# A change to a kernel

A Trainium2 kernel in Tile for eight cores. Each change is traced through the code before it is run; then its result is given, and at the end why.

## The inputs

From the reference program:

~~~python
kernel_name = 'mk_seq_preln_d1_jaxref_r4_bbcf32'
~~~

The reference program's inputs, by name, type and shape, before any split over the cores:

~~~text
L0_attn_x: bfloat16 [2, 2048, 512]
L0_attn_wq_w: bfloat16 [512, 512]
L0_attn_wq_b: bfloat16 [512]
L0_attn_wk_w: bfloat16 [512, 512]
L0_attn_wk_b: bfloat16 [512]
L0_attn_wkl_w: bfloat16 [512, 128]
L0_attn_wkl_b: bfloat16 [128]
L0_attn_wv_w: bfloat16 [512, 512]
L0_attn_wv_b: bfloat16 [512]
L0_attn_wvl_w: bfloat16 [512, 128]
L0_attn_wvl_b: bfloat16 [128]
L0_attn_upk_w: bfloat16 [16, 128, 32]
L0_attn_upk_b: bfloat16 [16, 32]
L0_attn_upv_w: bfloat16 [16, 128, 32]
L0_attn_upv_b: bfloat16 [16, 32]
L0_attn_wo_w: bfloat16 [512, 512]
L0_attn_wo_b: bfloat16 [512]
L0_ffn_gate_w: bfloat16 [8, 512]
L0_ffn_w_gate: bfloat16 [8, 512, 352]
L0_ffn_w_up: bfloat16 [8, 512, 352]
L0_ffn_w_down: bfloat16 [8, 352, 512]
L0_ffn_sw_gate: bfloat16 [512, 352]
L0_ffn_sw_up: bfloat16 [512, 352]
L0_ffn_sw_down: bfloat16 [352, 512]
~~~

## The kernel

This version passes the check below. Lines that stand in the diff are not repeated here, as marked.

~~~python
import concourse.bass as bass
import concourse.tile as tile
from concourse import mybir
from concourse.kernels.custom_comms.mesh import (
    tile_mesh_allgather_device,
    tile_mesh_alltoall_device,
)
F32 = mybir.dt.float32
F16 = mybir.dt.float16
BF16 = mybir.dt.bfloat16
ACT = mybir.ActivationFunctionType
ALU = mybir.AluOpType
AX = mybir.AxisListType
GROUPS = [list(range(8))]
NEG = -3.0e38
MASKV = -1.0e30
def input_shard_spec():
    hd = ("core_b", "hbm")
    return {
        "L0_attn_wq_w": (None, hd),
        "L0_attn_wq_b": (hd,),
        "L0_attn_upk_w": (hd, None, None),
        "L0_attn_upv_w": (hd, None, None),
        "L0_attn_upv_b": (hd, None),
    }
def kernel(tc, ins, outs):
    nc = tc.nc
    out = outs[0]
    A = lambda n: ins["L0_attn_" + n]
    Fi = lambda n: ins["L0_ffn_" + n]
# ... lines 31 to 36 stand in the diff
    with contextlib.ExitStack() as es:
# ... lines 38 to 72 stand in the diff
        for dc in range(4):
            nc.sync.dma_start(out=gw[:, dc, :], in_=Fi("gate_w")[:, dc * 128:(dc + 1) * 128].rearrange("e p -> p e"))
        xres = big.tile([128, 4, D], BF16, name="xres")
        for b in range(2):
            for j in range(4):
                nc.sync.dma_start(out=xres[64 * b:64 * b + 64, j, :],
                                  in_=xflat[bass.ds(pid * 64 + b * S + j * 512, 64), :])
        wob = cst.tile([128, D], BF16, name="wob")
        nc.sync.dma_start(out=wob[:], in_=A("wo_b")[:].unsqueeze(0).to_broadcast([128, D]))
        wg = big.tile([128, 4, NF], BF16, name="wg")
        wu = big.tile([128, 4, NF], BF16, name="wu")
        wd = big.tile([128, NCH, D], BF16, name="wd")
        for (t, rn, sn) in ((wg, "w_gate", "sw_gate"), (wu, "w_up", "sw_up")):
            for dc in range(4):
                nc.sync.dma_start(out=t[:, dc, 0:2816].rearrange("p (e f) -> p e f", e=8),
                                  in_=Fi(rn)[:, dc * 128:(dc + 1) * 128, :].rearrange("e p f -> p e f"))
            nc.sync.dma_start(out=t[:, :, 2816:3168], in_=Fi(sn)[:, :].rearrange("(c p) f -> p c f", p=128))
        nc.sync.dma_start(out=wd[:, 0:22, :],
                          in_=Fi("w_down")[:, :, :].rearrange("e f d -> (e f) d").rearrange("(c p) d -> p c d", p=128))
# ... lines 92 to 275 stand in the diff
            nc.gpsimd.tensor_tensor(out=xbs[j // 2][:, j % 2, :], in0=xres[:, j, :], in1=wob[:], op=ALU.add)
        for j in range(4):
            px = ps1.tile([128, 512], F32, name="px", tag="p1")
            av = at[j][:].rearrange("p (b g) t -> p g b t", b=2)
            for g in range(4):
# ... lines 281 to 296 stand in the diff
            nc.vector.max(out=v8[:], in_=lg[:])
            msk = wk_pool.tile([128, 8], F32, name="msk")
            nc.vector.tensor_scalar(msk[:], lg[:], v8[:, 1:2], None, op0=ALU.is_ge)
            nv = wk_pool.tile([128, 1], F32, name="nv")
            nc.vector.tensor_scalar(nv[:], v8[:, 0:1], -1.0, None, op0=ALU.mult)
            ex = wk_pool.tile([128, 8], F32, name="ex")
            nc.scalar.activation(ex[:], lg[:], ACT.Exp, bias=nv[:], scale=1.0)
            em = wk_pool.tile([128, 8], F32, name="em")
            sm = wk_pool.tile([128, 1], F32, name="sm")
            nc.vector.tensor_tensor(out=em[:], in0=ex[:], in1=msk[:], op=ALU.mult)
            nc.vector.tensor_reduce(out=sm[:], in_=em[:], axis=AX.X, op=ALU.add)
            rsm = wk_pool.tile([128, 1], F32, name="rsm")
            nc.vector.reciprocal(rsm[:], sm[:])
            gt = wk_pool.tile([128, 128], F16, name="gt")
            nc.gpsimd.memset(gt[:], 0.0)
            nc.vector.tensor_scalar(gt[:, 0:8], em[:], rsm[:], None, op0=ALU.mult)
            nc.vector.memset(gt[:, 8:9], 1.0)
            pg = ps1.tile([128, 128], F16, name="pg", tag="p1")
# ... lines 315 to 322 stand in the diff
            cs = slice(c * 128, c * 128 + m)
# ... lines 324 to 330 stand in the diff
                G = ps1.tile([128, 512], F32, name="G", tag="p1")
                nc.tensor.matmul(G[:m, :], lhsT=sel[:, cs], rhs=gT[:], start=True, stop=True)
                tt = wk_pool.tile([128, 512], F16, name="tt")
                nc.vector.tensor_tensor(out=tt[:m, :], in0=gu[:m, 1, :], in1=sg[:m, :], op=ALU.mult)
                nc.vector.tensor_tensor(out=hc(c)[0][:m, hc(c)[1], :], in0=G[:m, :], in1=tt[:m, :], op=ALU.mult)
# ... lines 336 to 347 stand in the diff
                tile_mesh_allgather_device(tc, ev[:], yo[:, fs], "R p f -> S p R f", replica_groups=GROUPS)
                for b in range(2):
                    nc.sync.dma_start(out=out[b, j * 512:(j + 1) * 512, fs].rearrange("(r t) d -> t r d", t=64),
                                      in_=ev[64 * b:64 * b + 64, :, :])
~~~

## The check

Each version is built for the chip and then run in the instruction-level simulator with its race detector on. The run must end, and the outputs must be finite and agree with the reference within bounds. A version can fail by a data race, a semaphore race, a deadlock, NaN or inf, wrong values, a read of memory that it has not written, or a refusal by the build. The simulator fills memory that was never written with NaN and refuses most reads of bytes that still belong to an earlier tile. Tile gives a tile its slot at its first write; tiles of one tag take their slots in the order in which the code first writes them, while other ready work may be reordered; a deadlock over slots is found when the kernel is built. The race detector takes semaphore waits and drains, with what follows from them, as order. Queue order serves between TensorE's matmuls and transposes, except in the row-tile case below; on another engine it does not order a compute instruction's write after an earlier compute instruction's read, whatever the distance. It also counts as data races, when nothing orders them, two engines on one PSUM bank and 32-partition quadrant, reads included; two matmuls from different row tiles of one tiling mode into one bank and quadrant; and two Pool instructions in which different Q7 cores both read or both write the same 16 partitions, the cores being counted from each operand's start partition. A wait on an engine's compute instruction covers its earlier compute instructions. Most reads of SBUF or PSUM bytes last written under another tensor's name are refused, padding included.

## Change 1, to the kernel above

~~~diff
--- before.py
+++ after.py
@@ -31,6 +31,7 @@
     x = A("x")
     S, D, NF = 2048, 512, 3168
     NCH = 25
+    SC = 32.0 ** -0.5
     pid = nc.partition_id()
     xflat = x[:, :, :].rearrange("b s d -> (b s) d")
     import contextlib
@@ -38,35 +39,44 @@
         cst = es.enter_context(tc.sbuf_pool(name="cst", bufs=1))
         wk_pool = es.enter_context(tc.sbuf_pool(name="wk", bufs=2))
         big = es.enter_context(tc.sbuf_pool(name="big", bufs=1))
-        ppool = es.enter_context(tc.sbuf_pool(name="pp", bufs=2))
-        ps1 = es.enter_context(tc.psum_pool(name="ps1", bufs=2))
+        ppool = es.enter_context(tc.sbuf_pool(name="pp", bufs=4))
+        ps1 = es.enter_context(tc.psum_pool(name="ps1", bufs=3))
         ps2 = es.enter_context(tc.psum_pool(name="ps2", bufs=2))
         psO = es.enter_context(tc.psum_pool(name="psO", bufs=1))
-        xt = big.tile([128, 16, D], BF16, name="xt")
-        for c in range(4):
-            src = xflat[bass.ds((pid // 4) * S + c * 512, 512), :]
-            eng = nc.sync if c % 2 == 0 else nc.scalar
-            eng.dma_start(out=xt[:, 4 * c:4 * c + 4, :], in_=src.rearrange("(t p) d -> p t d", p=128))
-        wq = cst.tile([128, 4, 128], BF16, name="wq")
-        nc.scalar.dma_start(out=wq[:], in_=A("wq_w")[:, :].rearrange("(c p) o -> p c o", p=128))
-        bq = cst.tile([128, 1], BF16, name="bq")
-        nc.scalar.dma_start(out=bq[:], in_=A("wq_b")[:].unsqueeze(1))
         wlat = {}
         for n in ("k", "v"):
             wT = big.tile([128, 4, D], BF16, name="w%sT" % n, tag="ev", bufs=4)
             wn = big.tile([128, 4, D], BF16, name="w%sn" % n, tag="ev", bufs=4)
-            nc.sync.dma_start(out=wn[:], in_=A("w%s_w" % n)[:, :].rearrange("(c p) o -> p c o", p=128))
             wl = cst.tile([128, 4, 128], BF16, name="w%sl" % n)
-            nc.scalar.dma_start(out=wl[:], in_=A("w%sl_w" % n)[:, :].rearrange("(c p) o -> p c o", p=128))
             up = cst.tile([128, 4, 32], BF16, name="up%s" % n)
-            nc.scalar.dma_start(out=up[:], in_=A("up%s_w" % n)[:, :, :].rearrange("h l e -> l h e"))
             wlat[n] = (wn, wT, wl, up)
+        xt = big.tile([128, 16, D], BF16, name="xt")
+        wq = cst.tile([128, 4, 128], BF16, name="wq")
+        bq = cst.tile([128, 2], BF16, name="bq")
         bv = cst.tile([128, 4], BF16, name="bv")
-        nc.scalar.dma_start(out=bv[:], in_=A("wv_b")[:].rearrange("(c p) -> p c", p=128))
         bvl = cst.tile([128, 1], BF16, name="bvl")
-        nc.scalar.dma_start(out=bvl[:], in_=A("wvl_b")[:].unsqueeze(1))
         upvb = cst.tile([128, 1], BF16, name="upvb")
-        nc.scalar.dma_start(out=upvb[:], in_=A("upv_b")[:, :].rearrange("h e -> (h e)").unsqueeze(1))
+        def xload(eng, c):
+            src = xflat[bass.ds((pid // 4) * S + c * 512, 512), :]
+            eng.dma_start(out=xt[:, 4 * c:4 * c + 4, :], in_=src.rearrange("(t p) d -> p t d", p=128))
+        nc.sync.dma_start(out=wlat["k"][0][:], in_=A("wk_w")[:, :].rearrange("(c p) o -> p c o", p=128))
+        nc.scalar.dma_start(out=wlat["k"][2][:], in_=A("wkl_w")[:, :].rearrange("(c p) o -> p c o", p=128))
+        nc.scalar.dma_start(out=wlat["k"][3][:], in_=A("upk_w")[:, :, :].rearrange("h l e -> l h e"))
+        nc.gpsimd.memset(bq[:], 0.0)
+        xload(nc.sync, 0)
+        nc.scalar.dma_start(out=wq[:], in_=A("wq_w")[:, :].rearrange("(c p) o -> p c o", p=128))
+        nc.scalar.dma_start(out=wlat["v"][0][:], in_=A("wv_w")[:, :].rearrange("(c p) o -> p c o", p=128))
+        xload(nc.sync, 1)
+        for s in range(2):
+            nc.scalar.dma_start(out=bq[64 * s:64 * s + 32, :],
+                                in_=A("wq_b")[:].rearrange("(pr s e) -> s e pr", s=2, e=32)[s])
+        nc.scalar.dma_start(out=wlat["v"][2][:], in_=A("wvl_w")[:, :].rearrange("(c p) o -> p c o", p=128))
+        nc.scalar.dma_start(out=wlat["v"][3][:], in_=A("upv_w")[:, :, :].rearrange("h l e -> l h e"))
+        xload(nc.sync, 2)
+        xload(nc.sync, 3)
+        nc.sync.dma_start(out=bv[:], in_=A("wv_b")[:].rearrange("(c p) -> p c", p=128))
+        nc.sync.dma_start(out=bvl[:], in_=A("wvl_b")[:].unsqueeze(1))
+        nc.sync.dma_start(out=upvb[:], in_=A("upv_b")[:, :].rearrange("h e -> (h e)").unsqueeze(1))
         wo = cst.tile([128, 4, D], BF16, name="wo")
         nc.sync.dma_start(out=wo[:], in_=A("wo_w")[:, :].rearrange("(c p) o -> p c o", p=128))
         gw = cst.tile([128, 4, 8], BF16, name="gw")
@@ -92,184 +102,311 @@
         nc.sync.dma_start(out=wd[:, 22:24, :], in_=Fi("sw_down")[0:256, :].rearrange("(c p) d -> p c d", p=128))
         nc.sync.dma_start(out=wd[0:96, 24, :], in_=Fi("sw_down")[256:352, :])
         ident = cst.tile([128, 128], F16, name="ident")
+        identb = cst.tile([128, 128], BF16, name="identb")
         nc.gpsimd.memset(ident[:], 1.0)
         nc.gpsimd.affine_select(out=ident[:], in_=ident[:], pattern=[[1, 128]], base=0, channel_multiplier=-1,
                                 compare_op=ALU.is_equal, fill=0.0)
-        identb = cst.tile([128, 128], BF16, name="identb")
         nc.gpsimd.tensor_copy(out=identb[:], in_=ident[:])
         ones = cst.tile([128, 32], BF16, name="ones")
         nc.gpsimd.memset(ones[:], 1.0)
-        orow = cst.tile([128, 128], BF16, name="orow")
-        nc.gpsimd.memset(orow[:], 0.0)
-        for h in range(4):
-            nc.vector.memset(orow[32 * h:32 * h + 1, :], 1.0)
-        mask = cst.tile([128, 512], F32, name="mask")
-        nc.gpsimd.memset(mask[:], 0.0)
-        nc.gpsimd.affine_select(out=mask[:, 384:512], in_=mask[:, 384:512], pattern=[[-1, 128]], base=0,
-                                channel_multiplier=1, compare_op=ALU.is_ge, fill=MASKV)
-        mE = cst.tile([128, 4, 128], BF16, name="mE")
-        mM = cst.tile([128, 4, 128], BF16, name="mM")
-        nc.gpsimd.memset(mE[:], 0.0)
-        nc.gpsimd.memset(mM[:], 0.0)
-        for h in range(4):
-            hs = slice(32 * h, 32 * h + 32)
-            nc.gpsimd.affine_select(out=mE[hs], in_=mE[hs], pattern=[[-32, 4], [1, 128]], base=0, channel_multiplier=-1,
+        mhalf = cst.tile([128, 4], F32, name="mhalf")
+        nc.gpsimd.memset(mhalf[:], -0.5)
+        arow = cst.tile([128, 1], F32, name="arow")
+        nc.gpsimd.memset(arow[:], 0.0)
+        for s in range(2):
+            nc.gpsimd.memset(arow[64 * s + 32:64 * s + 33, :], 1.0)
+        mE = cst.tile([128, 2, 128], BF16, name="mE")
+        m1 = cst.tile([128, 2, 128], BF16, name="m1")
+        m2 = cst.tile([128, 2, 128], BF16, name="m2")
+        for t in (mE, m1, m2):
+            nc.gpsimd.memset(t[:], 0.0)
+        for s in range(2):
+            hs = slice(64 * s, 64 * s + 64)
+            nc.gpsimd.affine_select(out=mE[hs], in_=mE[hs], pattern=[[-64, 2], [1, 128]], base=0, channel_multiplier=-1,
                                     compare_op=ALU.not_equal, fill=1.0)
-            nc.gpsimd.affine_select(out=mM[hs], in_=mM[hs], pattern=[[-32, 4], [1, 128]], base=0, channel_multiplier=-1,
+            nc.gpsimd.affine_select(out=m2[hs], in_=m2[hs], pattern=[[-64, 2], [1, 128]], base=0, channel_multiplier=-1,
                                     compare_op=ALU.is_ge, fill=MASKV)
-        negm = []
-        for t in range(4):
-            nm = cst.tile([128, 128], BF16, name="negm%d" % t)
+            nc.gpsimd.affine_select(out=m1[hs], in_=m1[hs], pattern=[[64, 2], [-1, 128]], base=0, channel_multiplier=1,
+                                    compare_op=ALU.is_ge, fill=MASKV)
+        ngm = []
+        for t in range(2):
+            nm = cst.tile([128, 2, 2, 128], F16, name="ngm%d" % t)
             nc.gpsimd.memset(nm[:], 0.0)
-            negm.append(nm)
+            ngm.append(nm)
+        wqp = cst.tile([128, 4, 2, 128], BF16, name="wqp")
+        nc.gpsimd.memset(wqp[:], 0.0)
+        wkp = cst.tile([128, 4, 2, 128], F16, name="wkp")
+        nc.gpsimd.memset(wkp[:], 0.0)
+        wvo = cst.tile([128, 4, 128], F16, name="wvo")
+        Vx = big.tile([128, 16, 128], F16, name="V")
+        strips = lambda t: t[:].rearrange("p c r (s e) -> p (c r s) e", s=2)[:, :, 0:32]
+        nc.gpsimd.tensor_copy(out=strips(wqp), in_=wq[:].rearrange("p c (h e) -> p (c h) e", e=32))
+        bqf = cst.tile([128, 2], F32, name="bqf")
+        nc.gpsimd.tensor_scalar(bqf[:], bq[:], SC, None, op0=ALU.mult)
+        sel = cst.tile([128, NF], F16, name="sel")
+        tieb = cst.tile([128, 8], F32, name="tieb")
         eps = cst.tile([128, 1], F32, name="eps")
-        nc.gpsimd.memset(eps[:], 1e-5)
-        sel = cst.tile([128, NF], F16, name="sel")
-        nc.gpsimd.memset(sel[:], 1.0)
-        nc.gpsimd.affine_select(out=sel[:], in_=sel[:], pattern=[[1, NF]], base=0, channel_multiplier=-352,
-                                compare_op=ALU.is_ge, fill=0.0)
-        nc.gpsimd.affine_select(out=sel[:], in_=sel[:], pattern=[[-1, NF]], base=351, channel_multiplier=352,
-                                compare_op=ALU.is_ge, fill=0.0)
-        tieb = cst.tile([128, 8], F32, name="tieb")
-        nc.gpsimd.iota(tieb[:], pattern=[[1, 8]], base=0, channel_multiplier=0, allow_small_or_imprecise_dtypes=True)
-        nc.gpsimd.tensor_scalar(tieb[:], tieb[:], -1e-6, 0.0, op0=ALU.mult, op1=ALU.add)
-        wown = {}
-        for n in ("k", "v"):
+        def late_constants():
+            nc.gpsimd.memset(eps[:], 1e-5)
+            nc.gpsimd.memset(sel[:], 1.0)
+            nc.gpsimd.affine_select(out=sel[:], in_=sel[:], pattern=[[1, NF]], base=0, channel_multiplier=-352,
+                                    compare_op=ALU.is_ge, fill=0.0)
+            nc.gpsimd.affine_select(out=sel[:], in_=sel[:], pattern=[[-1, NF]], base=351, channel_multiplier=352,
+                                    compare_op=ALU.is_ge, fill=0.0)
+            nc.gpsimd.iota(tieb[:], pattern=[[1, 8]], base=0, channel_multiplier=0, allow_small_or_imprecise_dtypes=True)
+            nc.gpsimd.tensor_scalar(tieb[:], tieb[:], -1e-6, 0.0, op0=ALU.mult, op1=ALU.add)
+        def fold(n):
             wn, wT, wl, up = wlat[n]
             for oc in range(4):
                 pt = ps1.tile([128, 512], BF16, name="pt", tag="p1")
                 for dc in range(4):
                     nc.tensor.transpose(pt[:, dc * 128:(dc + 1) * 128], wn[:, dc, oc * 128:(oc + 1) * 128], identb[:])
-                nc.vector.tensor_copy(out=wT[:, oc, :], in_=pt[:])
-            pw = ps2.tile([128, 512], F32, name="pw", tag="p2")
+                if oc % 2 == 0:
+                    nc.vector.tensor_copy(out=wT[:, oc, :], in_=pt[:])
+                else:
+                    nc.scalar.copy(wT[:, oc, :], pt[:])
+            pw = ps1.tile([128, 512], F32, name="pw", tag="p1")
             for oc in range(4):
                 nc.tensor.matmul(pw[:], lhsT=wl[:, oc, :], rhs=wT[:, oc, :], start=oc == 0, stop=oc == 3)
             wlT = cst.tile([128, D], F16, name="wl%sT" % n)
             nc.scalar.copy(wlT[:], pw[:])
-            pw2 = ps2.tile([128, 512], F32, name="pw2", tag="p2")
+            pw2 = ps1.tile([128, 512], F32, name="pw2", tag="p1")
             for dc in range(4):
                 nc.tensor.matmul(pw2[:, dc * 128:(dc + 1) * 128], lhsT=wlT[:, dc * 128:(dc + 1) * 128],
                                  rhs=up[:].rearrange("p h e -> p (h e)"), start=True, stop=True)
-            wo_n = cst.tile([128, 4, 128], F16, name="wown%s" % n)
-            nc.scalar.copy(wo_n[:].rearrange("p c o -> p (c o)"), pw2[:])
-            wown[n] = wo_n
-        pb = ps1.tile([128, 512], F32, name="pb", tag="p1")
-        for oc in range(4):
-            nc.tensor.matmul(pb[:, 0:1], lhsT=wlat["v"][2][:, oc, :], rhs=bv[:, oc:oc + 1], start=oc == 0, stop=oc == 3)
-        bvl2 = cst.tile([128, 1], F16, name="bvl2")
-        nc.vector.tensor_tensor(out=bvl2[:], in0=pb[:, 0:1], in1=bvl[:], op=ALU.add)
-        pb2 = ps1.tile([128, 512], F32, name="pb2", tag="p1")
-        nc.tensor.matmul(pb2[:, 0:1], lhsT=wlat["v"][3][:].rearrange("p h e -> p (h e)"), rhs=bvl2[:], start=True, stop=True)
+            if n == "k":
+                nc.vector.tensor_copy(out=strips(wkp), in_=pw2[:].rearrange("p (g e) -> p g e", e=32))
+            else:
+                nc.vector.tensor_copy(out=wvo[:].rearrange("p c o -> p (c o)"), in_=pw2[:])
         bvo = cst.tile([128, 1], F32, name="bvo")
-        nc.vector.tensor_tensor(out=bvo[:], in0=pb2[:, 0:1], in1=upvb[:], op=ALU.add)
-        bqf = cst.tile([128, 1], F32, name="bqf")
-        nc.vector.tensor_copy(out=bqf[:], in_=bq[:])
-        def layernorm(xin, xn_out, stat_src=None):
-            st = wk_pool.tile([128, 6], F32, name="st")
-            nc.vector.bn_stats(out=st[:], in_=xin)
-            mv = wk_pool.tile([128, 2], F32, name="mv")
-            nc.vector.bn_aggr(out=mv[:], in_=st[:])
-            sd = wk_pool.tile([128, 1], F32, name="sd")
-            nc.scalar.activation(sd[:], mv[:, 1:2], ACT.Sqrt, bias=eps[:], scale=1.0)
-            rs = wk_pool.tile([128, 1], F32, name="rs")
-            nc.vector.reciprocal(rs[:], sd[:])
-            nc.vector.tensor_scalar(xn_out, xin, mv[:, 0:1], rs[:], op0=ALU.subtract, op1=ALU.mult)
-        xnT = big.tile([128, 4, S], F16, name="xnT")
-        qT = big.tile([128, S], F16, name="qT")
-        kT = big.tile([128, S], F16, name="kT")
-        V = big.tile([128, 16, 128], F16, name="V")
-        SC = 32.0 ** -0.5
+        def vbias():
+            pb = ps1.tile([128, 512], F32, name="pb", tag="p1")
+            for oc in range(4):
+                nc.tensor.matmul(pb[:, 0:1], lhsT=wlat["v"][2][:, oc, :], rhs=bv[:, oc:oc + 1], start=oc == 0, stop=oc == 3)
+            bvl2 = cst.tile([128, 1], F16, name="bvl2")
+            nc.vector.tensor_tensor(out=bvl2[:], in0=pb[:, 0:1], in1=bvl[:], op=ALU.add)
+            pb2 = ps1.tile([128, 512], F32, name="pb2", tag="p1")
+            nc.tensor.matmul(pb2[:, 0:1], lhsT=wlat["v"][3][:].rearrange("p h e -> p (h e)"), rhs=bvl2[:], start=True, stop=True)
+            nc.vector.tensor_tensor(out=bvo[:], in0=pb2[:, 0:1], in1=upvb[:], op=ALU.add)
+        def norm_stats(src, nt):
+            st = wk_pool.tile([128, 4, 6], F32, name="st")
+            mv = wk_pool.tile([128, 4, 2], F32, name="mv")
+            for t in range(nt):
+                nc.vector.bn_stats(out=st[:, t, :], in_=src(t))
+            for t in range(nt):
+                nc.vector.bn_aggr(out=mv[:, t, :], in_=st[:, t, :])
+            ve = wk_pool.tile([128, 4], F32, name="ve")
+            nc.gpsimd.tensor_scalar(ve[:, :nt], mv[:, :nt, 1], 1e-5, None, op0=ALU.add)
+            rs = wk_pool.tile([128, 4], F32, name="rs")
+            nc.gpsimd.tensor_tensor(out=rs[:, :nt], in0=ve[:, :nt], in1=mhalf[:, :nt], op=ALU.pow)
+            return mv, rs
+        xnTs, qg, kc = [], [], []
         for c in range(4):
+            xnTs.append(big.tile([128, 4, 512], F16, name="xnT%d" % c))
+            kc.append(big.tile([128, 2, 512], F16, name="kc%d" % c))
+            for u in range(2):
+                qg.append(big.tile([128, 2, 256], F16, name="qg%d" % (2 * c + u)))
+        def ln(c):
+            mv, rs = norm_stats(lambda t: xt[:, 4 * c + t, :], 4)
             for t in range(4):
-                i = 4 * c + t
-                xn = wk_pool.tile([128, D], F16, name="xn")
-                layernorm(xt[:, i, :], xn[:])
+                xn = wk_pool.tile([128, D], F16, name="xn", bufs=4)
+                nc.vector.tensor_scalar(xn[:], xt[:, 4 * c + t, :], mv[:, t, 0:1], rs[:, t:t + 1],
+                                        op0=ALU.subtract, op1=ALU.mult)
                 pt = ps1.tile([128, 4, 128], F16, name="pt2", tag="p1")
                 for dc in range(4):
                     nc.tensor.transpose(pt[:, dc, :], xn[:, dc * 128:(dc + 1) * 128], ident[:])
-                nc.vector.tensor_copy(out=xnT[:, :, i * 128:(i + 1) * 128], in_=pt[:])
-            sl = slice(c * 512, (c + 1) * 512)
-            pq = ps2.tile([128, 512], F32, name="pq", tag="p2")
-            for dc in range(4):
-                nc.tensor.matmul(pq[:], lhsT=wq[:, dc, :], rhs=xnT[:, dc, sl], start=dc == 0, stop=dc == 3)
-            nc.vector.tensor_scalar(qT[:, sl], pq[:], bqf[:], SC, op0=ALU.add, op1=ALU.mult)
-            pk = ps2.tile([128, 512], F32, name="pk", tag="p2")
-            for dc in range(4):
-                nc.tensor.matmul(pk[:], lhsT=wown["k"][:, dc, :], rhs=xnT[:, dc, sl], start=dc == 0, stop=dc == 3)
-            nc.scalar.copy(kT[:, sl], pk[:])
+                nc.scalar.copy(xnTs[c][:, :, t * 128:(t + 1) * 128], pt[:])
+        def proj(c):
+            xc = xnTs[c]
+            pk = ps2.tile([128, 2, 512], F32, name="pk", tag="p2")
+            for pr in range(2):
+                for dc in range(4):
+                    nc.tensor.matmul(pk[:, pr, :], lhsT=wkp[:, dc, pr, :], rhs=xc[:, dc, :], start=dc == 0, stop=dc == 3)
+            nc.scalar.activation(kc[c][:], pk[:], ACT.Identity, bias=arow[:], scale=1.0)
+            pq = ps2.tile([128, 2, 512], F32, name="pq", tag="p2")
+            for pr in range(2):
+                for dc in range(4):
+                    nc.tensor.matmul(pq[:, pr, :], lhsT=wqp[:, dc, pr, :], rhs=xc[:, dc, :], start=dc == 0, stop=dc == 3)
+            for u in range(2):
+                for pr in range(2):
+                    nc.scalar.activation(qg[2 * c + u][:, pr, :], pq[:, pr, 256 * u:256 * u + 256], ACT.Identity,
+                                         bias=bqf[:, pr:pr + 1], scale=SC)
             pv = ps1.tile([128, 4, 128], F32, name="pv", tag="p1")
             for t in range(4):
-                i = 4 * c + t
-                for dc in range(4):
-                    nc.tensor.matmul(pv[:, t, :], lhsT=xnT[:, dc, i * 128:(i + 1) * 128], rhs=wown["v"][:, dc, :],
+                for dc in range(4):
+                    nc.tensor.matmul(pv[:, t, :], lhsT=xc[:, dc, t * 128:(t + 1) * 128], rhs=wvo[:, dc, :],
                                      start=dc == 0, stop=dc == 3)
-            nc.scalar.copy(V[:, 4 * c:4 * c + 4, :], pv[:])
-        at = []
-        for j in range(4):
-            negmT = wk_pool.tile([128, 512], BF16, name="negmT", tag="negmT", bufs=2)
-            for t in range(4):
-                i = 4 * j + t
-                mx = wk_pool.tile([128, 4, 4], F32, name="mx")
-                for c in range(j + 1):
-                    w = 512 if c < j else 128 * (t + 1)
+            nc.scalar.copy(Vx[:, 4 * c:4 * c + 4, :], pv[:])
+        mxs = {}
+        def p1_banks(g):
+            for t in range(2):
+                i = 2 * g + t
+                for c in range(i // 4 + 1):
+                    for pr in range(2):
+                        yield ("p1", g, t, c, pr)
+            yield ("fin", g)
+        def p1_bank(g, t, c, pr):
+            i = 2 * g + t
+            if (g, t) not in mxs:
+                mxs[(g, t)] = wk_pool.tile([128, 4, 4], F32, name="mx", tag="mx", bufs=4)
+            mx = mxs[(g, t)]
+            last = c == i // 4
+            w = 128 * (i % 4 + 1) if last else 512
+            ss = []
+            for s in range(2):
+                hs = slice(64 * s, 64 * s + 64)
+                s1 = ps1.tile([128, 512], F32, name="s1", tag="p1")
+                ss.append(s1)
+                nc.tensor.matmul(s1[:, :w], lhsT=qg[g][hs, pr, t * 128:(t + 1) * 128], rhs=kc[c][hs, pr, 0:w],
+                                 start=True, stop=not last)
+            if last:
+                for half in range(2):
+                    for s in range(2):
+                        hs = slice(64 * s, 64 * s + 64)
+                        nc.tensor.matmul(ss[s][:, w - 128:w], lhsT=mE[hs, half, :], rhs=m1[hs, half, :],
+                                         start=False, stop=half == 1)
+            for s in range(2):
+                nc.vector.tensor_reduce(out=mx[:, 2 * pr + s, c:c + 1], in_=ss[s][:, :w], axis=AX.X, op=ALU.max)
+        def p1_fin(g):
+            nm = ngm[g % 2]
+            for t in range(2):
+                ncol = (2 * g + t) // 4 + 1
+                nc.vector.tensor_reduce(out=nm[:, t, :, :].rearrange("p r (s e) -> p (r s) e", s=2)[:, :, 32],
+                                        in_=mxs[(g, t)][:, :, :ncol], axis=AX.X, op=ALU.max, negate=True)
+            pt = ps1.tile([128, 2, 256], F32, name="ptm", tag="p1")
+            for pr in range(2):
+                nc.tensor.matmul(pt[:, pr, :], lhsT=ident[:], rhs=qg[g][:, pr, :], start=True, stop=False)
+                for t in range(2):
+                    nc.tensor.matmul(pt[:, pr, t * 128:(t + 1) * 128], lhsT=nm[:, t, pr, :], rhs=ident[:],
+                                     start=False, stop=t == 1)
+            nc.scalar.copy(qg[g][:], pt[:])
+        Ps, ORs = {}, {}
+        def p2_scores(g, kp, pr):
+            diag = kp == g
+            s2 = ps2.tile([128, 2, 512], F32, name="s2", tag="p2")
+            w = 384 if diag else 512
+            for u in range(2):
+                kb = 2 * kp + u
+                q0 = 128 if diag and u == 1 else 0
+                for s in range(2):
+                    hs = slice(64 * s, 64 * s + 64)
+                    nc.tensor.matmul(s2[:, s, 256 * u:256 * u + 256 - q0],
+                                     lhsT=kc[kb // 4][hs, pr, (kb % 4) * 128:(kb % 4 + 1) * 128],
+                                     rhs=qg[g][hs, pr, q0:256], start=True, stop=not diag)
+                if diag:
+                    for half in range(2):
+                        for s in range(2):
+                            hs = slice(64 * s, 64 * s + 64)
+                            nc.tensor.matmul(s2[:, s, 256 * u:256 * u + 128], lhsT=mE[hs, half, :], rhs=m2[hs, half, :],
+                                             start=False, stop=half == 1)
+            P = ppool.tile([128, 2, 512], BF16, name="P")
+            nc.scalar.activation(P[:, :, :w], s2[:, :, :w], ACT.Exp)
+            Ps[(g, kp, pr)] = P
+        def p2_values(g, kp):
+            if kp == 0:
+                ORs[g] = psO.tile([128, 2, 256], F32, name="OR", tag="OR")
+            OR = ORs[g]
+            for u in range(2):
+                kb = 2 * kp + u
+                q0 = 128 if kp == g and u == 1 else 0
+                for o in range(2):
                     for h in range(4):
                         hs = slice(32 * h, 32 * h + 32)
-                        s1 = ps1.tile([128, 512], F32, name="s1", tag="p1")
-                        nc.tensor.matmul(s1[:, :w], lhsT=qT[hs, i * 128:(i + 1) * 128],
-                                         rhs=kT[hs, c * 512:c * 512 + w], start=True, stop=True)
-                        if c < j:
-                            nc.vector.tensor_reduce(out=mx[:, h, c:c + 1], in_=s1[:, :w], axis=AX.X, op=ALU.max)
-                        else:
-                            junk = wk_pool.tile([128, 512], BF16, name="junk")
-                            nc.vector.tensor_tensor_reduce(
-                                out=junk[:, :w], in0=s1[:, :w], in1=mask[:, 512 - w:512], scale=1.0, scalar=NEG,
-                                op0=ALU.add, op1=ALU.max, accum_out=mx[:, h, c:c + 1])
-                nc.vector.tensor_reduce(out=negm[t][:].rearrange("p (h r) -> p h r", r=32)[:, :, 0],
-                                        in_=mx[:, :, :j + 1], axis=AX.X, op=ALU.max, negate=True)
-                pt = ps1.tile([128, 128], BF16, name="ptm", tag="p1")
-                nc.tensor.transpose(pt[:], negm[t][:], identb[:])
-                nc.vector.tensor_copy(out=negmT[:, t * 128:(t + 1) * 128], in_=pt[:])
-            O = psO.tile([128, 512], F32, name="O", tag="O")
-            R = psO.tile([128, 512], F32, name="R", tag="R")
-            nkb = 4 * j + 4
-            for kb in range(nkb):
-                off = max(0, kb - 4 * j) * 128
-                w = 512 - off
-                P = ppool.tile([128, 4, 512], BF16, name="P")
-                for hp in range(2):
-                    s2 = ps2.tile([128, 2, 512], F32, name="s2", tag="p2")
-                    for hh in range(2):
-                        h = 2 * hp + hh
-                        hs = slice(32 * h, 32 * h + 32)
-                        nc.tensor.matmul(s2[:, hh, :w], lhsT=kT[hs, kb * 128:(kb + 1) * 128],
-                                         rhs=qT[hs, j * 512 + off:j * 512 + 512], start=True, stop=False)
-                        nc.tensor.matmul(s2[:, hh, :w], lhsT=orow[hs, :], rhs=negmT[hs, off:512],
-                                         start=False, stop=kb < 4 * j)
-                        if kb >= 4 * j:
-                            for r in range(4):
-                                nc.tensor.matmul(s2[:, hh, 0:128], lhsT=mE[hs, r, :], rhs=mM[hs, r, :],
-                                                 start=False, stop=r == 3)
-                    nc.scalar.activation(P[:, 2 * hp:2 * hp + 2, :w], s2[:, :, :w], ACT.Exp)
-                for h in range(4):
-                    hs = slice(32 * h, 32 * h + 32)
-                    nc.tensor.matmul(O[hs, off:512], lhsT=V[:, kb, hs], rhs=P[:, h, :w], start=kb == 0, stop=kb == nkb - 1,
-                                     tile_position=(0, 32 * h))
-                for h in range(4):
-                    hs = slice(32 * h, 32 * h + 32)
-                    nc.tensor.matmul(R[hs, off:512], lhsT=ones[:], rhs=P[:, h, :w], start=kb == 0, stop=kb == nkb - 1,
-                                     tile_position=(0, 32 * h))
-            rc = wk_pool.tile([128, 512], F32, name="rc", bufs=2)
-            nc.vector.reciprocal(rc[:], R[:])
-            an = wk_pool.tile([128, 512], F32, name="an", bufs=2)
-            nc.vector.tensor_tensor(out=an[:], in0=O[:], in1=rc[:], op=ALU.mult)
-            snd = wk_pool.tile([128, 8, 64], F16, name="snd", bufs=2)
-            nc.gpsimd.tensor_scalar(snd[:].rearrange("p r t -> p (r t)"), an[:], bvo[:], 0.0, op0=ALU.add, op1=ALU.add)
+                        P = Ps[(g, kp, h // 2)]
+                        nc.tensor.matmul(OR[hs, o, q0:256], lhsT=Vx[:, kb, hs] if o == 0 else ones[:],
+                                         rhs=P[:, h % 2, 256 * u:256 * u + 256 - q0], start=kb == 0 and o == 0,
+                                         stop=kb == 2 * g + 1, tile_position=(0, 32 * h), skip_group_check=True)
+        snds, at = {}, {}
+        def p2_fin(g):
+            OR = ORs[g]
+            j = g // 2
+            rc = wk_pool.tile([128, 256], F32, name="rc")
+            nc.vector.reciprocal(rc[:], OR[:, 1, :])
+            an = wk_pool.tile([128, 256], F32, name="an")
+            nc.vector.tensor_tensor(out=an[:], in0=OR[:, 0, :], in1=rc[:], op=ALU.mult)
+            if j not in snds:
+                snds[j] = wk_pool.tile([128, 8, 64], F16, name="snd")
+            u = g % 2
+            nc.gpsimd.tensor_scalar(snds[j][:, 4 * u:4 * u + 4, :].rearrange("p r t -> p (r t)"), an[:], bvo[:], 0.0,
+                                    op0=ALU.add, op1=ALU.add)
+        def exchange(j):
             aj = big.tile([128, 8, 64], F16, name="at%d" % j)
-            tile_mesh_alltoall_device(tc, aj[:], snd[:], replica_groups=GROUPS)
-            at.append(aj)
-        x1 = big.tile([128, 4, D], F32, name="x1", tag="xnT")
-        x2T = big.tile([128, 4, 512], F16, name="x2T")
-        gT = big.tile([128, 512], F16, name="gT")
+            tile_mesh_alltoall_device(tc, aj[:], snds[j][:], replica_groups=GROUPS)
+            at[j] = aj
+        def do_p1(items):
+            for it in items:
+                if it[0] == "p1":
+                    p1_bank(*it[1:])
+                else:
+                    p1_fin(it[1])
+        pend = []
+        def flush():
+            while pend:
+                p2_values(*pend.pop(0))
+        def weave(g, items):
+            items = list(items)
+            n = g + 1
+            for kp in range(n):
+                a, b = len(items) * kp // n, len(items) * (kp + 1) // n
+                mid = (a + b) // 2
+                do_p1(items[a:mid])
+                for pr in range(2):
+                    p2_scores(g, kp, pr)
+                do_p1(items[mid:b])
+                flush()
+                pend.append((g, kp))
+        E = mybir.EngineType
+        with tc.manual_schedule(engines={E.PE, E.Activation, E.DVE}):
+            fold("k")
+            ln(0)
+            fold("v")
+            vbias()
+            proj(0)
+            ln(1)
+            do_p1(p1_banks(0))
+            proj(1)
+            weave(0, p1_banks(1))
+            ln(2)
+            flush()
+            p2_fin(0)
+            late_constants()
+            weave(1, p1_banks(3))
+            proj(2)
+            flush()
+            p2_fin(1)
+        exchange(0)
+        with tc.manual_schedule(engines={E.PE, E.Activation, E.DVE}):
+            ln(3)
+            weave(3, p1_banks(5))
+            proj(3)
+            flush()
+            p2_fin(3)
+            weave(5, p1_banks(7))
+            flush()
+            p2_fin(5)
+            weave(7, p1_banks(6))
+            flush()
+            p2_fin(7)
+            weave(6, p1_banks(4))
+            flush()
+            p2_fin(6)
+        exchange(3)
+        with tc.manual_schedule(engines={E.PE, E.Activation, E.DVE}):
+            weave(4, p1_banks(2))
+            flush()
+            p2_fin(4)
+        exchange(2)
+        with tc.manual_schedule(engines={E.PE, E.Activation, E.DVE}):
+            weave(2, [])
+            flush()
+            p2_fin(2)
+        exchange(1)
+        def layernorm(xin, xn_out):
+            mv, rs = norm_stats(lambda t: xin, 1)
+            nc.vector.tensor_scalar(xn_out, xin, mv[:, 0, 0:1], rs[:, 0:1], op0=ALU.subtract, op1=ALU.mult)
+        x1s = [big.tile([128, D], F32, name="x1_%d" % j, tag="kc%d" % j) for j in range(4)]
+        x2T = [big.tile([128, 512], F16, name="x2T%d" % dc, tag="qg%d" % dc) for dc in range(4)]
+        gT = big.tile([128, 512], F16, name="gT", tag="qg4")
         nc.gpsimd.memset(gT[:], 0.0)
         xbs = [big.tile([128, 2, D], F32, name="xb%d" % k, tag="ev", bufs=4) for k in range(2)]
         for j in range(4):
@@ -281,16 +418,17 @@
                 atg = wk_pool.tile([128, 2, 64], F16, name="atg")
                 nc.gpsimd.tensor_copy(out=atg[:], in_=av[:, g, :, :])
                 nc.tensor.matmul(px[:], lhsT=atg[:].rearrange("p b t -> p (b t)"), rhs=wo[:, g, :], start=g == 0, stop=g == 3)
-            nc.vector.tensor_tensor(out=x1[:, j, :], in0=px[:], in1=xbs[j // 2][:, j % 2, :], op=ALU.add)
-            xn = wk_pool.tile([128, D], F16, name="xn2", tag="xn")
-            layernorm(x1[:, j, :], xn[:])
+            nc.vector.tensor_tensor(out=x1s[j][:], in0=px[:], in1=xbs[j // 2][:, j % 2, :], op=ALU.add)
+            xn = wk_pool.tile([128, D], F16, name="xn2", tag="xn", bufs=4)
+            layernorm(x1s[j][:], xn[:])
             pt = ps1.tile([128, 4, 128], F16, name="pt3", tag="p1")
             for dc in range(4):
                 nc.tensor.transpose(pt[:, dc, :], xn[:, dc * 128:(dc + 1) * 128], ident[:])
-            nc.vector.tensor_copy(out=x2T[:, :, j * 128:(j + 1) * 128], in_=pt[:])
+            for dc in range(4):
+                nc.vector.tensor_copy(out=x2T[dc][:, j * 128:(j + 1) * 128], in_=pt[:, dc, :])
             pl = ps1.tile([128, 512], F32, name="pl", tag="p1")
             for dc in range(4):
-                nc.tensor.matmul(pl[:, 0:8], lhsT=x2T[:, dc, j * 128:(j + 1) * 128], rhs=gw[:, dc, :], start=dc == 0, stop=dc == 3)
+                nc.tensor.matmul(pl[:, 0:8], lhsT=x2T[dc][:, j * 128:(j + 1) * 128], rhs=gw[:, dc, :], start=dc == 0, stop=dc == 3)
             lg = wk_pool.tile([128, 8], F32, name="lg")
             nc.vector.tensor_tensor(out=lg[:], in0=pl[:, 0:8], in1=tieb[:], op=ALU.add)
             v8 = wk_pool.tile([128, 8], F32, name="v8")
@@ -315,8 +453,8 @@
             nc.tensor.transpose(pg[:], gt[:], ident[:])
             nc.vector.tensor_copy(out=gT[:, j * 128:(j + 1) * 128], in_=pg[:])
         hTs = [big.tile([128, 16, 512], F16, name="hTa", tag="xt")]
-        for n in ("qT", "kT", "V"):
-            hTs.append(big.tile([128, 4, 512], F16, name="hT" + n, tag=n))
+        for n in range(3):
+            hTs.append(big.tile([128, 4, 512], F16, name="hTb%d" % n, tag="xnT%d" % n))
         hc = lambda c: (hTs[0], c) if c < 16 else (hTs[1 + (c - 16) // 4], (c - 16) % 4)
         for c in range(NCH):
             m = 128 if c < 24 else 96
@@ -324,7 +462,7 @@
             gu = ps2.tile([128, 2, 512], F32, name="gu", tag="p2")
             for k, wt in enumerate((wg, wu)):
                 for dc in range(4):
-                    nc.tensor.matmul(gu[:m, k, :], lhsT=wt[:, dc, cs], rhs=x2T[:, dc, :], start=dc == 0, stop=dc == 3)
+                    nc.tensor.matmul(gu[:m, k, :], lhsT=wt[:, dc, cs], rhs=x2T[dc][:], start=dc == 0, stop=dc == 3)
             sg = wk_pool.tile([128, 512], F16, name="sg")
             nc.scalar.activation(sg[:m, :], gu[:m, 0, :], ACT.Silu)
             if c < 22:
@@ -336,12 +474,12 @@
             else:
                 nc.vector.tensor_tensor(out=hc(c)[0][:m, hc(c)[1], :], in0=gu[:m, 1, :], in1=sg[:m, :], op=ALU.mult)
         for j in range(4):
-            py = psO.tile([128, 512], F32, name="py", tag="O" if j % 2 == 0 else "R")
+            py = psO.tile([128, 512], F32, name="py", tag="OR")
             for c in range(NCH):
                 m = 128 if c < 24 else 96
                 nc.tensor.matmul(py[:], lhsT=hc(c)[0][:m, hc(c)[1], j * 128:(j + 1) * 128], rhs=wd[:m, c, :], start=c == 0, stop=c == NCH - 1)
             yo = wk_pool.tile([128, 512], BF16, name="yo")
-            nc.vector.tensor_tensor(out=yo[:], in0=py[:], in1=x1[:, j, :], op=ALU.add)
+            nc.vector.tensor_tensor(out=yo[:], in0=py[:], in1=x1s[j][:], op=ALU.add)
             for hf in range(2):
                 fs = slice(256 * hf, 256 * hf + 256)
                 ev = big.tile([128, 8, 256], BF16, name="ev", tag="ev", bufs=4)
~~~

### Trace

1. Hunks, in order.
 - SC moves up. `pp` goes to 4 buffers and `ps1` to 3. Loads are reordered; `bq` becomes [128,2] with a memset.
 - Constants: `mhalf`, `arow`, `mE`, `m1`, `m2`, `ngm`, padded `wqp`/`wkp`, `wvo`, `late_constants`.
 - Attention is recut into functions over eight query groups g of 256 rows. `xnT`, `kc` and `qg` become separate tiles. One `OR` bank replaces O and R. `snds[j]` is filled in halves, and the order is 0, 1, 3, 5, 7, 6, 4, 2 under `manual_schedule` for PE, ACT and DVE.
 - Tail: `x1s`, `x2T`, `gT`, `hTb` reuse the tags `kc`, `qg`, `xnT`; `py` uses tag `OR`.

2. PSUM space. `ps1` holds 3 banks, `ps2` holds 2 × [128,2,512] F32 = 4 banks, and `psO` holds [128,2,256] F32 = 1 bank. The total is 8 of 8, which fits.

3. SBUF space per partition.
 - `big`: 16384 (xt) + 16384 (ev) + 4096 (xres) + 25344 + 25344 + 25600 (weights) + 16384 (xnT) + 8192 (kc) + 8192 (qg) + 4096 (V) + 4096 (at) = 154112.
 - `cst` is about 26784, `pp` 8192, `wk` about 18560.
 - The sum is about 207648 bytes against the about 208 KiB usable. The printed tiles fit; what the mesh helpers allocate is not printed.

4. Is the padded layout consistent? `strips` picks columns 0:32 of each 64, in order (c r s), against `wq` viewed as (c h), so h = 2·pr + s. `bq` is zeroed and loaded at partitions 64s..64s+32, with column pr. Rows 32 and 96 of `pq` and `pk` are zero, because those columns of `wqp`/`wkp` were memset. `arow` then makes those rows of `kc` equal 1. In `p1_bank` the matching `qg` rows are 0, so the maxima see plain scores.

5. Does `p1_fin` place −max correctly? `nm[:, t, pr, 64s+32]` receives `mx[:, 2*pr+s, :ncol]` reduced and negated. The matmul with `rhs=ident` puts nm[q, m] at row m, so rows 32 and 96 of `qg` get −max. The pr=1 `start=True` clears the bits of the whole bank, but the pr=0 group has already issued all its matmuls, so nothing is lost.

6. Are the masks right? `mE` has a 1 where column = 64·half + p. `m1` keeps 64·half + p ≥ n, so key ≤ query with queries on partitions. `m2` keeps n ≥ 64·half + p, so query ≥ key with keys on partitions. Both triangles agree with their layouts.

7. Do row tiles meet in one bank? In `p1_bank`, s=0 uses rows 0:64 and s=1 rows 64:128, each with its own `s1` tile. In `p2_scores`, `s2[:, s, :]` is one bank per s, and the mask matmuls keep the same `hs`. No bank sees two row tiles while it is live.

8. Does `OR` accumulate correctly? For kb=0, o=0, each h starts with `first_mm` in its own quadrant. Then o=1 writes without it into cleared columns, which overwrites. The Trainium skill's PSUM page gives this as a working idiom: `first_mm` only on the first matmul of the bank × quadrant, with disjoint columns. For the diagonal u=1, q0=128 touches only columns already written. This holds.

9. Is every producer emitted before its use? `p1_banks(3)` follows `proj(1)`, 5 follows `proj(2)`, 7 follows `proj(3)`, and 6, 4, 2 come later. Each `weave(g)` follows its `p1_fin(g)`. `OR` has one buffer, and each `flush()` plus `p2_fin(g)` precedes the next group's first `p2_values`. `mx` has 4 buffers with two used per g, so that rotation closes too.

10. Does the `snd` tag have enough slots for the new order? The line is `snds[j] = wk_pool.tile([128, 8, 64], F16, name="snd")`, with no `bufs`, and the pool line is `name="wk", bufs=2`. All four tiles share two slots. Each lives from its first half's `p2_fin` to `exchange(j)`.
 - `p2_fin(0)` writes snd0 (slot A), `p2_fin(1)` completes it, and `exchange(0)` frees A.
 - `p2_fin(3)`: j=1, snd1 takes B. Its other half comes from `p2_fin(2)`, the last group.
 - `p2_fin(5)`: j=2, snd2 takes A once `exchange(0)` is done. Its other half comes from `p2_fin(4)`.
 - `p2_fin(7)`: j=3, snd3 needs a third slot. A is held until `exchange(2)`, B until `exchange(1)`.

11. Could the holders finish while snd3 waits? Pool is not in the manual engine set, so its later work might be reordered. `exchange(2)` needs the Pool `tensor_scalar` of `p2_fin(4)`, which reads `an` of g=4. The tag `an` has no `bufs` either, so two slots.
 - First writes in order: an0, an1, an3, an5, an7, an6, an4, an2.
 - an7 takes the slot of an3 and an6 that of an5; both of those were read by Pool writes to snd1 and snd2, which can complete.
 - an7 and an6 are each read only by Pool writes into snd3, which has no slot. So neither is released.
 - an4, a DVE write, therefore has no slot.
 
 The cycle is: snd3 waits for `exchange(2)` (or `exchange(1)`); that waits for `p2_fin(4)` (or `p2_fin(2)`); that waits for an4; an4 waits for an7 or an6; those wait for snd3. For `exchange(1)` the path is longer still, since an2 comes after an4. Reordering on Pool opens no way out.

12. Was the old order free of this? Formerly each `snd` was filled by one instruction and sent in the same trip of j, so two slots sufficed. The half-filled tiles held across groups are new.

13. Remaining places. `x1s` takes the `kc` tags, `x2T` and `gT` the `qg` tags, and `hTb` the `xnT` tags, all after their last uses in code order. `ALU.pow` on Pool with SBUF operands: the Trainium skill does not say whether `tensor_tensor` takes it, so it stays a small refusal risk. Pool reads `mv`, which is in SBUF, so the ban on PSUM is respected. `ve[:, :nt]` and `rs[:, :nt]` are written before they are read.

14. Weighing. The masks, accumulation flags, row tiles and producer order all close. The slot cycle of steps 10 and 11 depends on no timing and arises on every schedule. It would be met while the kernel is built, before any value or race is examined. The forecast is a deadlock over the two `snd` slots at `p2_fin(7)`.

Verdict before the run: it deadlocks (chance of passing: 4 in 100).

### Result

The version deadlocked.

~~~text
concourse.bass_interp.DeadlockException: Deadlock detected!
Tile gt_2892 (needed by I-2893, InstMemset from kernel.py::449) is waiting for a slot of tag 'gt' (without tag= or offset=, a tile's tag is its name) of pool 'wk' (bufs=2); all of that tag's slots are held by gt_2770, gt_2831.
Tile snd_1978 (needed by I-1979, InstTensorScalarPtr from kernel.py::330) is waiting for a slot of tag 'snd' (without tag= or offset=, a tile's tag is its name) of pool 'wk' (bufs=2); all of that tag's slots are held by snd_1264, snd_1591.
Tile an_2567 (needed by I-2568, InstTensorTensor from kernel.py::326) is waiting for a slot of tag 'an' (without tag= or offset=, a tile's tag is its name) of pool 'wk' (bufs=2); all of that tag's slots are held by an_1976, an_2309.
Tile OR_2608 (needed by I-2609, InstMatmult from kernel.py::316) is waiting for a slot of tag 'OR' (without tag= or offset=, a tile's tag is its name) of pool 'psO' (bufs=1); all of that tag's slots are held by OR_2373.
Tile x2T2_2706 (needed by I-2747, InstTensorCopy from kernel.py::428) is waiting for a slot of tag 'qg2' of pool 'big' (bufs=1); all of that tag's slots are held by qg2_247.
If the tiles on a line above must be live at the same time, raise bufs= for their tag or give some of them another tag.
Core 0, ins I-2318, InstRemoteDMABroadcastHostgenTriggerAnt from custom_comms/mesh.py::144 deadlocked waiting for instruction I-1979, InstTensorScalarPtr from kernel.py::330 to complete in instruction I-2318
Core 0, ins I-2318, InstRemoteDMABroadcastHostgenTriggerAnt from custom_comms/mesh.py::144 deadlocked waiting for instruction I-2311, InstTensorScalarPtr from kernel.py::330 to complete in instruction I-2318
Core 0, ins I-2319, InstRemoteWaitInc from custom_comms/mesh.py::156 deadlocked waiting for instruction I-2318, InstRemoteDMABroadcastHostgenTriggerAnt from custom_comms/mesh.py::144 to complete in instruction I-2319
[cut]
~~~

## Trying a fix

Steps 10 and 11 found this. The message's `snd_1978` is snd3, `snd_1264` and `snd_1591` are snd1 and snd2; `an_1976` and `an_2309` are an7 and an6, `an_2567` is an4. snd1, snd2 and snd3 overlap, so tag `snd` needs three slots; snd3 can follow snd0.

~~~diff
--- before.py
+++ after.py
@@ -326,5 +326,5 @@
             nc.vector.tensor_tensor(out=an[:], in0=OR[:, 0, :], in1=rc[:], op=ALU.mult)
             if j not in snds:
-                snds[j] = wk_pool.tile([128, 8, 64], F16, name="snd")
+                snds[j] = wk_pool.tile([128, 8, 64], F16, name="snd", bufs=3)
             u = g % 2
             nc.gpsimd.tensor_scalar(snds[j][:, 4 * u:4 * u + 4, :].rearrange("p r t -> p (r t)"), an[:], bvo[:], 0.0,
~~~

With three slots, snd0, snd1 and snd2 take one each, and snd3 takes snd0's after `exchange(0)`, which waits for no later group. Then an7 and an6 are read and an4 gets a slot; the waits on `OR`, `qg2` and `gt` lie behind those. The third slot adds 1024 bytes, about 208672 bytes of about 208 KiB, though the mesh helpers' share is unprinted. The main risk is a race or wrong value in the recut attention, which the deadlock hid. Chance of passing: 80 in 100.

The patched version passed the check.

The pass confirms that three slots are enough, and that nothing behind the deadlock fails the check; the patched version was not run on a chip. The patch cures the fault for the check and keeps the whole change. It gives up 1024 bytes per partition, and snd3 still has to wait until `exchange(0)` releases snd0. The tag `an` keeps its two slots, which suffice once snd3 can be written.

## Why change 1 failed

The deciding rule is in the code and the page's account of the check: a tag has `bufs` slots, and a slot is free only after its tile's last access. Before the change, each `snd` was written by one instruction and sent in the same trip of `j`, so at no point did a half-filled tile hold a slot while a later one needed it.

On a chip. The build stops while the instructions are being ordered, so no program exists and nothing reaches a chip.

The trace in hindsight. Steps 10 and 11 decided it, and both hold: the live tiles of tag `snd` outnumber its slots, and tag `an` closes the cycle. The space total of 207648 bytes recomputes from the printed tiles; the repair adds 1024 bytes, and the pass shows that the helpers' share, which rests on unprinted code, fits as well. Step 13's doubt about `ALU.pow` on Pool is settled for the build and the simulator by the patched version, which keeps that line. The same pass bears out the closings on masks, accumulation flags and row tiles, for the simulator only.

To carry over. When a reordered loop fills one tile in several visits, list first write and last read of each tile of its tag in the new order, and compare the largest live count with `bufs`; then check whether the tags that feed it can still advance while it waits.
